# A change to a kernel

A Trainium2 kernel in raw Bass. Each change is traced through the code before it is run; then its result is given, and at the end why.

## The inputs

From the reference program:

~~~python
kernel_name = 'mk_xattn_ffn_d1_seqx_r8_f7d8eb'
~~~

The reference program's inputs, by name, type and shape:

~~~text
x: float32 [32, 56, 128]
ctx_1024: float32 [32, 1500, 128]
mask_BxSxS2_bf1: bool [32, 56, 1500]
L0_xattn_Wk: float32 [128, 128]
L0_xattn_bk: float32 [128]
L0_xattn_Wq: float32 [128, 128]
L0_xattn_bq: float32 [128]
L0_xattn_Wv: float32 [128, 128]
L0_xattn_bv: float32 [128]
L0_xattn_Wo: float32 [128, 128]
L0_xattn_bo: float32 [128]
L0_ffn_gate_w: float32 [128, 8]
L0_ffn_gate_b: float32 [8]
L0_ffn_w1: float32 [8, 128, 512]
L0_ffn_b1: float32 [8, 512]
L0_ffn_w2: float32 [8, 512, 128]
L0_ffn_b2: float32 [8, 128]
~~~

## The kernel

This version passes the check below. Parts that the changes do not touch are left out, as marked.

~~~python
from contextlib import ExitStack
import numpy as np
import concourse.bass as bass
from concourse import mybir
B, S, S2, D = 32, 56, 1500, 128
H, HD = 16, 8
E, FF, TOP_K = 8, 512, 2
CAP = int(1.25 * B * S / E)
SLOT_TILES, SLOT_TILE = 3, 96
SLOTS = SLOT_TILE * SLOT_TILES
PAD = 64
PAIRS = B // 2
GP = 2
GROUPS = PAIRS // GP
GT = GP * 2 * PAD
UNITS = 2 * PAIRS
KEYS = S + 1
HP = H // 2
# ... lines 19 to 35 stand in the diff
WQK = WQK_TOKEN + PAIRS
WVO_GATE, WVO_GB, WVO_BO = 2 * D, 2 * D + E, 2 * D + E + GP * E
WVO = WVO_BO + D
SCALE = float(1.0 / np.sqrt(np.float32(HD)))
def act_order():
    uses = [("k", 0), ("norm", 0), ("q", 0), ("norm", 1), ("qk", 1)]
# ... lines 42 to 54 left out
def wait(eng, sem, value):
    if value <= 0:
        return
    eng.wait_ge(sem, value)
def hold(eng, passed):
    eng.sem_inc(passed, 1)
def build(nc, x, ctx_t, ctx, mask, wqk, wvo, consts_b, w1, b1, w2, b2, out):
    f32, bf16, i32, u8 = mybir.dt.float32, mybir.dt.bfloat16, mybir.dt.int32, mybir.dt.uint8
    ALU, ACT, X = mybir.AluOpType, mybir.ActivationFunctionType, mybir.AxisListType.X
    add, sub, mult = ALU.add, ALU.subtract, ALU.mult
    with ExitStack() as stack:
        def sb(name, shape, dt=f32):
            return stack.enter_context(nc.sbuf_tensor(name, shape, dt))
        def sem(name):
            return stack.enter_context(nc.semaphore(name))
# ... lines 70 to 75 stand in the diff
        cb = sb("cb", [128, CB], bf16)
        ident_b, before, valid = cb[:, 0:128], cb[:, CB_BEFORE:CB_BEFORE + 128], cb[:, CB_VALID:CB_VALID + 128]
        causal, base_row, one_row_b = cb[:, CB_CAUSAL:CB_CAUSAL + S], cb[0:1, CB_BASE:CB_BASE + GP * E], cb[0:1, CB_ONE:CB]
        wqk_s = sb("wqk_s", [128, WQK])
        bk_s, bv_s = wqk_s[:, 2 * D + 1:2 * D + 2], wqk_s[:, 2 * D + 2:2 * D + 3]
        last_slot, head_of = wqk_s[:, WQK_LAST:WQK_LAST + E], wqk_s[:, WQK_HEAD:WQK_HEAD + HALF]
        expert_no, token = wqk_s[:, WQK_EXPERT:WQK_EXPERT + E], wqk_s[:, WQK_TOKEN:WQK]
        bqs = sb("bqs", [128, 1])
        minus_half, minus_one = sb("minus_half", [128, GP]), sb("minus_one", [128, GP])
        one_row = sb("one_row", [1, 128])
        wvo_s = sb("wvo_s", [128, WVO])
        bo_s = wvo_s[:, WVO_BO:WVO]
        b1_s = sb("b1_s", [128, E, FC])
        b2_s = sb("b2_s", [128, E, D])
        xs = sb("xs", [128, PAIRS, D])
        x2 = sb("x2", [128, PAIRS, D])
        ctxT = sb("ctxT", [128, B, 2, PAD])
        m8 = sb("m8", [128, PAIRS, S], u8)
        mc = sb("mc", [128, PAIRS, S], bf16)
        some = sb("some", [128, PAIRS], bf16)
        bias = sb("bias", [128, PAIRS, PAD], bf16)
        rows_kept = sb("rows_kept", [1, 1])
        all_gone = sb("all_gone", [1, 1], i32)
        key_sum = sb("key_sum", [128, D])
        keys_c = sb("keys_c", [128, KCH, D])
# ... lines 101 to 107 stand in the diff
        keys = [sb(f"keys{i}", [128, GT]) for i in range(2)]
        head_keys = [sb(f"head_keys{i}", [128, HALF, GT]) for i in range(2)]
        vals = [sb(f"vals{i}", [128, 2 * GP, HP, VW]) for i in range(2)]
        row_max = sb("row_max", [128, GP, H])
        probs = [sb(f"probs{p}", [128, H, PAD]) for p in range(GP)]
# ... lines 113 to 116 left out
        stat2, mv2 = sb("stat2", [128, GP, 6]), [sb(f"mv2_{i}", [128, GP, 2]) for i in range(2)]
        ve2, rs2 = sb("ve2", [128, GP]), sb("rs2", [128, GP])
        rec = [sb(f"rec{i}", [128, GP, REC]) for i in range(RECS)]
        xn2T = sb("xn2T", [128, GT])
        top = sb("top", [128, GP, E])
        top_i = sb("top_i", [128, GP, E], mybir.dt.uint32)
# ... lines 123 to 130 left out
        slot_i = [sb(f"slot_i{i}", [128, TOP_K, GP], i32) for i in range(2)]
        w1_s = sb("w1_s", [128, E, FF])
        w2_s = sb("w2_s", [128, E, FC, D])
        xg = sb("xg", [SLOT_TILE, E, SLOT_TILES, REC])
        xgT = [sb(f"xgT{i}", [128, SLOTS]) for i in range(2)]
        hid = [sb(f"hid{i}", [128, FC, SLOTS]) for i in range(2)]
# ... lines 137 to 174 stand in the diff
            return ring_b[RING[kind, t] % 2]
        def filled(kind, t):
            return RING[kind, t] + 1
        def post(kind, t):
            return post_b[POST[kind, t] % 2]
        def posted(kind, t):
            return POST[kind, t] + 1
        def tile_in(sems, t):
            return sems[min(t, 2)]
        def keys_copied(t):
            return 16 * H * len(range(2 if t % 2 == 0 else 1, t + 1, 2))
        def down(e, t):
# ... lines 187 to 192 stand in the diff
            sp.dma_start(ctxT[:, 0:2 * GP], ctx_t[:, 0:2 * GP]).then_inc(ctx_in[0], 16)
            sp.dma_start(xs[:, GP:2 * GP, :], x[:, GP:2 * GP, :]).then_inc(x_in[1], 16)
            sp.dma_start(ctxT[:, 2 * GP:4 * GP], ctx_t[:, 2 * GP:4 * GP]).then_inc(ctx_in[1], 16)
            sp.dma_start(xs[:, 2 * GP:, :], x[:, 2 * GP:, :]).then_inc(x_in[2], 16)
            sp.dma_start(ctxT[:, 4 * GP:], ctx_t[:, 4 * GP:]).then_inc(ctx_in[2], 16)
            def spread_keys(t):
                sp.wait_ge(ring_ev, filled("qk", t))
                wait(sp, score_d, GP * (t - 1))
                if t == 1:
                    sp.wait_ge(heads_clear, 1)
                for half in range(2):
                    for h in range(HALF):
                        rows = slice(PAD * half + HD * h, PAD * half + HD * (h + 1))
# ... lines 206 to 222 stand in the diff
            gp.memset(ident[:], 0.0).then_inc(const_step, 1)
            gp.memset(minus_half[:], -0.5).then_inc(const_step, 1)
            pool.wait_ge(const_step, 2)
            gp.affine_select(out=ident[:], in_=ident[:], compare_op=ALU.not_equal, fill=1.0, base=0,
                             pattern=[[-1, 128]], channel_multiplier=1).then_inc(ident_done, 1)
            gp.memset(minus_one[:], -1.0).then_inc(const_step, 1)
            gp.memset(mean[:], 0.0).then_inc(const_step, 1)
            gp.memset(earlier[:], 0.0).then_inc(earlier_d, 1)
            for i in range(2):
                gp.memset(vals[i][:], 0.0).then_inc(vals_clear, 1)
            def power1(t):
# ... lines 234 to 247 stand in the diff
                with pool.If(flag > 0):
                    gp.memset(key_sum[:], 0.0).then_inc(slow_step, 1)
                    quarters = ctx.rearrange("b (w c k) d -> (b w) c k d", w=KQ, k=KCH)
                    with pool.Fori(0, N_KCH) as c:
                        pool.wait_ge(slow_step, c * KCH + 1)
                        pool.dma_start(keys_c[:], quarters[:, c]).then_inc(slow_dma, 16)
                        pool.wait_ge(slow_dma, c * 16 + 16)
                        hold(pool, passed["pool"])
                        with pool.Fori(0, KCH) as k:
                            pool.wait_ge(slow_step, c * KCH + k + 1)
                            gp.tensor_tensor(key_sum[:], key_sum[:], keys_c[:, k, :], add).then_inc(slow_step, 1)
                    pool.wait_ge(slow_step, N_KCH * KCH + 1)
                    pool.dma_start(sums_d, key_sum[:]).then_inc(slow_dma, 16)
                    pool.wait_ge(slow_dma, 16 * N_KCH + 16)
                    pool.dma_start(quarter[:], sums_d.rearrange("(b w) d -> b w d", w=KQ)).then_inc(slow_dma, 16)
                    pool.wait_ge(slow_dma, 16 * N_KCH + 32)
                    for w in range(KQ):
                        gp.tensor_tensor(mean[:], mean[:], quarter[:, w, :], add).then_inc(slow_step, 1)
                        pool.wait_ge(slow_step, N_KCH * KCH + 2 + w)
# ... lines 267 to 279 stand in the diff
                wait(pool, xn2_d, GP * t)
                gp.tensor_tensor(rs2[:], ve2[:], minus_half[:], ALU.pow).then_inc(rs2_d, 1)
            def weigh(t):
                pool.wait_ge(onehot_d, t + 1)
                pool.wait_ge(ratio_d, t + 1)
                wait(pool, weigh_d, t)
                gp.tensor_scalar(den[:], ratio[:], 1.0, None, add).then_inc(weigh_step, 1)
                pool.wait_ge(weigh_step, 4 * t + 1)
                gp.tensor_tensor(weight[:, 0, :], den[:], minus_one[:], ALU.pow).then_inc(weigh_step, 1)
                pool.wait_ge(weigh_step, 4 * t + 2)
                gp.tensor_tensor(weight[:, 1, :], weight[:, 0, :], ratio[:], mult).then_inc(weigh_step, 1)
                pool.wait_ge(weigh_step, 4 * t + 3)
                gp.tensor_tensor(shares[:], onehot[:], weight[:].unsqueeze(3).broadcast_to([128, TOP_K, GP, E]), mult)\
                    .then_inc(weigh_step, 1)
                pool.wait_ge(weigh_step, 4 * t + 4)
                gp.tensor_tensor(rec[t % RECS][:, :, WEIGHT:WEIGHT + E], shares[:, 0], shares[:, 1], add).then_inc(weigh_d, 1)
            def count(t):
                pool.wait_ge(post_d, posted("rank", t))
                for p in range(GP):
                    pool.wait_ge(earlier_d, GP * t + p + 1)
# ... lines 300 to 305 stand in the diff
                hold(pool, passed["pool"])
                if t == 0:
                    pool.wait_ge(slots_cleared, 16)
                for p in range(GP):
                    for k in range(TOP_K):
                        gp.indirect_dma_start(
# ... lines 312 to 363 stand in the diff
        def _(act):
            sc = nc.scalar
            act.dma_start(wqk_s[:], wqk).then_inc(wqk_in, 16)
# ... lines 367 to 372 stand in the diff
                return sc.activation(queries[t % 2][:], ring(kind, t)[:, 0:GT], ACT.Identity, bias=bqs[:], scale=SCALE)
            def empty_keys(kind, t, first):
                act.wait_ge(ring_d, filled(kind, t))
# ... lines 376 to 382 stand in the diff
            def empty_qk(t):
                empty_queries("qk", t)
                empty_keys("qk", t, GT).then_inc(ring_ev, 1)
            def empty_norm(t):
                act.wait_ge(ring_d, filled("norm", t))
                if t:
                    act.wait_ge(ring_d, filled("qk" if t > 1 else "q", t - 1))
                sc.activation(xnT[:], ring("norm", t)[:, 0:GT], ACT.Copy).then_inc(ring_ev, 1)
            def empty_v(t):
# ... lines 392 to 396 left out
                for j in range(2):
                    half = slice(PAD * j, PAD * (j + 1))
                    last = sc.activation(vals[t % 2][half, :, :, (HD + 1) * j:(HD + 1) * j + HD],
# ... lines 400 to 412 left out
            def exponential(u):
                if not 0 <= u < UNITS:
                    return
                act.wait_ge(sub_d, u + 1)
                heads = probs[u // 2 % GP][:, HALF * (u % 2):HALF * (u % 2 + 1), 0:KEYS]
                sc.activation(heads, heads, ACT.Exp).then_inc(exp_d, 1)
            def evacuate(u):
# ... lines 420 to 423 left out
                if n >= 2:
                    act.wait_ge(post_d, posted("mix", n - 2))
                sc.activation(probsT[n % GP][:, 4 * i:4 * i + 4, :].rearrange("a h q -> a (h q)"), probT_b[i][:],
                              ACT.Copy).then_inc(probT_ev, 1)
            def ratios(t):
                act.wait_ge(gap_d, t + 1)
                wait(act, weigh_d, t)
# ... lines 431 to 443 stand in the diff
                evacuate(4 * (g - 1) + 3)
                if 0 <= g + 2 < GROUPS:
                    empty_qk(g + 2)
                if 0 <= g - 2 < GROUPS:
                    empty_moe(g - 2)
                if 0 <= g + 3 < GROUPS:
                    empty_norm(g + 3)
                exponential(4 * g + 2)
                evacuate(4 * g)
                if 0 <= g - 1 < GROUPS:
                    empty_y(g - 1)
                if 0 <= g - 2 < GROUPS:
                    ratios(g - 2)
# ... lines 457 to 467 stand in the diff
                    act.dma_start(w1_s[:], w1v).then_inc(w1_in, 16)
                if g == 3:
                    act.dma_start(w2_s[:], w2v).then_inc(w2_in, 16)
            act.wait_ge(wb_in, 32)
            def expert(e, i):
                act.wait_ge(xgT_d, e + 1)
                sc.activation(xgT[i][:], bank[4 + i][:, 0:SLOTS], ACT.Copy).then_inc(xgT_ev, 1)
                for f in (0, 2):
                    act.wait_ge(up_d, FC * e + f + 1)
                    sc.activation(hid[i][:, f, :], bank[f][:, 0:SLOTS], ACT.Relu, bias=b1_s[:, e, f:f + 1])\
# ... lines 478 to 483 stand in the diff
            def stats(first, tiles, stat, mv, stat_d, mv_d, done):
                for p in range(GP):
                    ve.bn_stats(stat[:, p, :], tiles[:, first + p, :]).then_inc(stat_d, 1)
                dve.wait_ge(stat_d, done + GP)
                hold(dve, passed["dve"])
                for p in range(GP):
                    ve.bn_aggr(mv[:, p, :], stat[:, p, :]).then_inc(mv_d, 1)
# ... lines 491 to 533 stand in the diff
                n, i = u // 2, u % 2
                p = n % GP
                heads = score_b[i][:].rearrange("q (h k) -> q h k", k=PAD)[:, :, 0:KEYS]
                rows = row_max[:, p, HALF * i:HALF * (i + 1)]
                dve.wait_ge(score_d, n + 1)
                ve.reduce_max(rows, heads, X).then_inc(max_d, 1)
                wait(dve, probT_d, u - 3)
                dve.wait_ge(max_d, u + 1)
                ve.tensor_tensor(probs[p][:, HALF * i:HALF * (i + 1), 0:KEYS], heads,
                                 rows.unsqueeze(2).broadcast_to([128, HALF, KEYS]), sub).then_inc(sub_d, 1)
            def divide(n):
# ... lines 545 to 549 left out
                if t:
                    dve.wait_ge(ring_d, filled("y", t - 1))
                ve.tensor_tensor(y[:, p, :].rearrange("q (h d) -> q h d", d=HD), heads[:, :, 0:HD],
                                 rden[:, p, :].unsqueeze(2).broadcast_to([128, H, HD]), mult).then_inc(post_read, 1)
            def residual(t):
                dve.wait_ge(xbo_d, t + 1)
                dve.wait_ge(post_d, posted("wo", t))
# ... lines 557 to 567 stand in the diff
                hold(dve, passed["dve"])
                for p in range(GP):
                    ve.max(top[:, p, :], gates[:, E * p:E * (p + 1)]).then_inc(top_d, 1)
                dve.wait_ge(top_d, GP * (t + 1))
                hold(dve, passed["dve"])
                for p in range(GP):
                    last = ve.max_index(top_i[:, p, :], top[:, p, :], gates[:, E * p:E * (p + 1)])
                last.then_inc(post_read, 1)
# ... lines 576 to 581 stand in the diff
                                 .broadcast_to([128, TOP_K, GP, E]), ALU.is_equal).then_inc(onehot_d, 1)
                dve.wait_ge(onehot_d, t + 1)
                wait(dve, earlier_d, GP * t + 1)
                ve.tensor_tensor(taken[:], onehot[:, 0], onehot[:, 1], add).then_inc(taken_d, 1)
            def slots(t):
                dve.wait_ge(post_d, posted("rank", t))
# ... lines 588 to 598 left out
                with nc.allow_low_precision(reason="slots are whole numbers, summed in float32"):
                    ve.reduce_sum(slot_i[t % 2][:], slot_k[:], X).then_inc(slot_d, 1)
            def mean_column(batches, last):
                dve.wait_ge(post_d, posted("mean", 0))
                n = batches.stop - batches.start
                step = ve.tensor_copy(ctxT[:, batches, :, S], post("mean", 0)[:, batches].unsqueeze(2).broadcast_to([128, n, 2]))
                step.then_inc(meanT_ev, 1)
# ... lines 606 to 632 stand in the diff
                    statistics1(g + 3)
                if 0 <= g - 2 < GROUPS:
                    divide(GP * (g - 2) + 1)
                if 0 <= g - 3 < GROUPS:
                    choose(g - 3)
            def expert(e, i):
                for f in (1, 3):
                    dve.wait_ge(up_d, FC * e + f + 1)
# ... lines 641 to 648 stand in the diff
                    .then_inc(b2w_d, 1)
                dve.wait_ge(b2w_d, e + 1)
                for t in range(SLOT_TILES):
                    dve.wait_ge(down_d, SLOT_TILES * e + (t + 1 if e == E - 1 else SLOT_TILES))
                    ve.scalar_tensor_tensor(ow[i][:, t, :], down(e, t), xg[:, e, t, WEIGHT + e:WEIGHT + e + 1], b2w[:, t, :],
                                            mult, add).then_inc(ow_d, 1)
# ... lines 655 to 660 stand in the diff
            def take_ring(kind, t):
                wait(pe, ring_ev, RING[kind, t] - 1)
                return ring(kind, t)
            def take_post(kind, t):
                wait(pe, post_read, POST[kind, t] - 1)
                return post(kind, t)
            def transposes(to, tiles):
                for p in range(GP):
                    last = tr(to[:, 128 * p:128 * (p + 1)], tiles[:, p, 0:D], ident[:])
# ... lines 670 to 673 left out
            def norm(t):
# ... lines 675 to 687 left out
            def values(t):
# ... lines 689 to 692 left out
                for b in range(2 * GP):
                    last = mm(to[:, D * b:D * (b + 1)], ctxT[:, 2 * GP * t + b].rearrange("c j k -> c (j k)"),
# ... lines 695 to 702 left out
            def scores_begin(n):
# ... lines 704 to 708 left out
                if n == GP:
                    pe.wait_ge(bias_late, 1)
                    pe.wait_ge(bias_gone, 1)
                lay_bias(n, 0)
            def scores(n):
                if not 0 <= n < PAIRS:
                    return
# ... lines 716 to 722 stand in the diff
                lay_bias(n, 1)
                for j in range(2):
                    first = 128 * (n % GP) + PAD * j
                    for i in range(2):
                        lanes = slice(HALF * HD * i, HALF * HD * (i + 1))
                        last = mm(score_heads(i)[PAD * j:PAD * (j + 1)], queries[t % 2][lanes, first:first + PAD],
# ... lines 729 to 731 left out
            def transpose_probs(u):
# ... lines 733 to 739 left out
                for h in range(4):
                    hp = 4 * i + h
                    last = tr(probT_b[i][:, 128 * h:128 * (h + 1)],
                              probs[p][:, 2 * hp:2 * hp + 2, :].rearrange("q h k -> q (h k)"), ident[:])
                last.then_inc(probT_d, 1)
            def mix(n):
# ... lines 746 to 751 left out
                for hp in range(HP):
                    for j in range(2):
                        last = mm(to[PAD * j:PAD * (j + 1), VW * hp:VW * (hp + 1)],
# ... lines 755 to 763 left out
            def output(t):
                pe.wait_ge(ring_ev, filled("y", t))
                to = take_post("wo", t)
                for p in range(GP):
                    last = mm(to[:, 128 * p:128 * (p + 1)], yT[:, 128 * p:128 * (p + 1)], wvo_s[:, D:2 * D],
                              start=True, stop=True)
                last.then_inc(post_d, 1)
            def gate(t):
# ... lines 772 to 775 left out
                for p in range(GP):
                    last = mm(to[:, E * p:E * (p + 1)], xn2T[:, 128 * p:128 * (p + 1)],
# ... lines 778 to 833 left out
            def transpose_slots(e, i):
                pe.wait_ge(xg_in[e], 16)
                wait(pe, xgT_ev, e - 1)
                for t in range(SLOT_TILES):
                    last = tr(bank[4 + i][:, SLOT_TILE * t:SLOT_TILE * (t + 1)], xg[:, e, t, 0:D],
                              ident[0:SLOT_TILE, 0:SLOT_TILE])
                last.then_inc(xgT_d, 1)
            def expert(e, i):
# ... lines 842 to 854 left out
                if e < E - 1:
                    for f in range(FC):
                        pe.wait_ge(hid_v if f % 2 else hid_a, 2 * e + 1 + f // 2)
                        for t in range(SLOT_TILES):
                            last = mm(down(e, t), hid[i][:, f, SLOT_TILE * t:SLOT_TILE * (t + 1)], w2_s[:, e, f, :],
# ... lines 860 to 919 left out
~~~

## The check

Each version is built for the chip and then run in the instruction-level simulator with its race detector on. The run must end, and the outputs must be finite and agree with the reference within bounds. A version can fail by a data race, a semaphore race, a deadlock, NaN or inf, wrong values, a read of memory that it has not written, or a refusal by the build. The simulator fills memory that was never written with NaN and refuses most reads of bytes that still belong to an earlier tile.

## Change 1, to the kernel above

~~~diff
--- before.py
+++ after.py
@@ -19,17 +19,17 @@
 HALF = H // 2
 VW = 2 * (HD + 1)
 FC = FF // 128
-WEIGHT, TOKEN = D, D + E
-REC = D + E + 1
+WEIGHT, TOKEN, LOWER = D, D + E, D + E + 1
+REC = D + E + 2
 RECS = 3
-N_OUT = PAIRS * 128
+N_DST = TOP_K * PAIRS * 128
 FAR = 8192.0
 GONE = -1.0e30
-OUT_CHUNKS = [(0, 4), (4, 6), (6, GROUPS)]
+CHUNKS = [(n, 4) for n in range(0, PAIRS, 4)]
 KQ = 4
 KCH = 25
 N_KCH = S2 // KQ // KCH
-WARM_START, WARM_SLOTS = 14, 20
+WARM_START, WARM_SLOTS = 11, 20
 CB_BEFORE, CB_VALID, CB_CAUSAL, CB_BASE, CB_ONE = 128, 256, 384, 384 + S, 384 + S + GP * E
 CB = CB_ONE + 128
 WQK_LAST, WQK_HEAD, WQK_EXPERT, WQK_TOKEN = 2 * D + 3, 2 * D + 3 + E, 2 * D + 3 + E + HALF, 2 * D + 3 + 2 * E + HALF
@@ -70,6 +70,7 @@
         def dram(name, shape, dt=f32):
             return nc.dram_tensor(name, shape, dt, kind="Internal").ap()
         slots_d = dram("slots_d", (E * SLOTS, REC))
+        choice_d = dram("choice_d", (N_DST, D))
         sums_d = dram("sums_d", (KQ * B, D))
         ident = sb("ident", [128, 128])
         warm = sb("warm", [128, 512], bf16)
@@ -101,7 +102,7 @@
         quarter = sb("quarter", [B, KQ, D])
         mean = sb("mean", [B, D])
         stat1, mv1 = sb("stat1", [128, GP, 6]), [sb(f"mv1_{i}", [128, GP, 2]) for i in range(2)]
-        ve1, rs1 = sb("ve1", [128, GP]), sb("rs1", [128, GP])
+        ve1, rs1, nb1 = (sb(n, [128, GP]) for n in ("ve1", "rs1", "nb1"))
         xn = sb("xn", [128, GP, D])
         xnT = sb("xnT", [128, GT])
         queries = [sb(f"queries{i}", [128, GT]) for i in range(2)]
@@ -137,38 +138,47 @@
         b2w = sb("b2w", [SLOT_TILE, SLOT_TILES, D])
         ow = [sb(f"ow{i}", [SLOT_TILE, SLOT_TILES, D]) for i in range(2)]
         dst_i = [sb(f"dst_i{i}", [SLOT_TILE, SLOT_TILES], i32) for i in range(2)]
+        upper = sb("upper", [SLOT_TILE, SLOT_TILES])
         zeros = sb("zeros", [128, E * SLOTS // 128, REC])
+        chosen = sb("chosen", [128, TOP_K, PAIRS, D])
         bank = [stack.enter_context(nc.psum_tensor(f"bank{i}", [128, 512], f32)) for i in range(8)]
         score_b, probT_b, ring_b, post_b = bank[0:2], bank[2:4], bank[4:6], bank[6:8]
         x_in = [sem(f"x_in{i}") for i in range(3)]
         ctx_in = [sem(f"ctx_in{i}") for i in range(3)]
         wqk_in, mask_in, wvo_in, wb_in, consts_in = (sem(n) for n in ("wqk_in", "mask_in", "wvo_in", "wb_in", "consts_in"))
         mean_done, meanT_ev, slow_dma, slow_step = (sem(n) for n in ("mean_done", "meanT_ev", "slow_dma", "slow_step"))
-        slots_cleared, zeros_done, empties_done = (sem(n) for n in ("slots_cleared", "zeros_done", "empties_done"))
-        passed = {n: sem(f"passed_{n}") for n in ("dve", "pool")}
+        slots_cleared, choices_cleared, zeros_done, empties_done = (
+            sem(n) for n in ("slots_cleared", "choices_cleared", "zeros_done", "empties_done"))
+        passed = {n: sem(f"passed_{n}") for n in ("dve", "pool", "act")}
         const_step, warm_done, one_done, bias_step, bias_done, bias_late, bias_gone, probs_clear, vals_clear = (
             sem(n) for n in ("const_step", "warm_done", "one_done", "bias_step", "bias_done", "bias_late", "bias_gone",
                              "probs_clear", "vals_clear"))
+        table_in = sem("table_in")
         ident_done, keys_clear, heads_clear = sem("ident_done"), sem("keys_clear"), sem("heads_clear")
         flag_step, flag_done, bqs_done = (sem(n) for n in ("flag_step", "flag_done", "bqs_done"))
-        stat1_d, mv1_d, ve1_d, rs1_d, xn_d, xbo_d = (sem(n) for n in ("stat1_d", "mv1_d", "ve1_d", "rs1_d", "xn_d", "xbo_d"))
+        stat1_d, mv1_d, ve1_d, rs1_d, nb1_d, xn_d, xbo_d = (
+            sem(n) for n in ("stat1_d", "mv1_d", "ve1_d", "rs1_d", "nb1_d", "xn_d", "xbo_d"))
         ring_d, ring_ev, post_d, post_read = (sem(n) for n in ("ring_d", "ring_ev", "post_d", "post_read"))
-        first_keys_d = sem("first_keys_d")
+        first_keys_d, second_keys_d = sem("first_keys_d"), sem("second_keys_d")
         head_keys_in = [sem(f"head_keys_in{i}") for i in range(2)]
         score_d, max_d, sub_d, exp_d = (sem(n) for n in ("score_d", "max_d", "sub_d", "exp_d"))
         probT_d, probT_ev, rden_d, y_d = (sem(n) for n in ("probT_d", "probT_ev", "rden_d", "y_d"))
         stat2_d, mv2_d, ve2_d, rs2_d, xn2_d = (sem(n) for n in ("stat2_d", "mv2_d", "ve2_d", "rs2_d", "xn2_d"))
-        top_d, onehot_d, gap_d, ratio_d, weigh_step, weigh_d, taken_d, earlier_d, place, slot_d, token_d = (
+        top_d, onehot_d, gap_d, ratio_d, weigh_step, weigh_d, taken_d, earlier_d, place, slot_d, token_d, lower_d = (
             sem(n) for n in ("top_d", "onehot_d", "gap_d", "ratio_d", "weigh_step", "weigh_d", "taken_d", "earlier_d", "place",
-                             "slot_d", "token_d"))
+                             "slot_d", "token_d", "lower_d"))
         disp_out = [sem(f"disp_out{i}") for i in range(RECS)]
-        w1_in, w2_in, x2_out = sem("w1_in"), sem("w2_in"), sem("x2_out")
+        w1_in, w2_in = sem("w1_in"), sem("w2_in")
         xg_in = [sem(f"xg_in{e}") for e in range(E)]
         xgT_d, xgT_ev, up_d, hid_a, hid_v = (sem(n) for n in ("xgT_d", "xgT_ev", "up_d", "hid_a", "hid_v"))
-        down_d, b2w_d, dst_d, ow_d, comb_out = (sem(n) for n in ("down_d", "b2w_d", "dst_d", "ow_d", "comb_out"))
+        down_d, b2w_d, upper_d, dst_d, ow_d = (sem(n) for n in ("down_d", "b2w_d", "upper_d", "dst_d", "ow_d"))
+        comb_out = [sem(f"comb_out{i}") for i in range(2)]
+        lower_in = sem("lower_in")
+        upper_in = [sem(f"upper_in{c}") for c in range(len(CHUNKS))]
+        lower_add, out_d, out_out = (sem(n) for n in ("lower_add", "out_d", "out_out"))
         block = stack.enter_context(nc.Block())
         slots_v = slots_d.rearrange("(e t p) r -> e p t r", t=SLOT_TILES, p=SLOT_TILE)
-        out_rows = out.rearrange("p n d -> (p n) d")
+        choice_v = choice_d.rearrange("(k p n) d -> p k n d", k=TOP_K, p=128)
         w1v = w1.rearrange("e d f -> d e f")
         w2v = w2.rearrange("e (f p) d -> p e f d", p=128)
         def ring(kind, t):
@@ -187,6 +197,13 @@
             if e == E - 1:
                 return bank[(4, 5, 7)[t]][0:SLOT_TILE, 0:D]
             return bank[6 + e % 2][0:SLOT_TILE, D * t:D * (t + 1)]
+        def load_upper(eng, c):
+            n, size = CHUNKS[c]
+            eng.dma_start(chosen[:, 1, n:n + size], choice_v[:, 1, n:n + size]).then_inc(upper_in[c], 16)
+        def store(eng, c):
+            n, size = CHUNKS[c]
+            eng.wait_ge(out_d, c + 1)
+            eng.dma_start(out[:, n:n + size, :], x2[:, n:n + size, :]).then_inc(out_out, 16)
         @block.sync
         def _(sp):
             sp.dma_start(xs[:, 0:GP, :], x[:, 0:GP, :]).then_inc(x_in[0], 16)
@@ -206,17 +223,22 @@
                         sp.dma_start(head_keys[t % 2][rows, h, :], keys[t % 2][rows, :]).then_inc(head_keys_in[t % 2], 16)
             for t in range(1, GROUPS):
                 spread_keys(t)
-            for first, last in OUT_CHUNKS:
-                sp.wait_ge(post_read, posted("wo", last - 1))
-                sp.dma_start(out[:, GP * first:GP * last, :], x2[:, GP * first:GP * last, :]).then_inc(x2_out, 16)
             for i in range(RECS):
                 uses = len(range(i, GROUPS, RECS))
                 sp.wait_ge(disp_out[i], 16 * TOP_K * GP * uses)
             for e in range(E):
                 sp.dma_start(xg[:, e], slots_v[e]).then_inc(xg_in[e], 16)
-            sp.wait_ge(x2_out, 16 * len(OUT_CHUNKS))
+            sp.wait_ge(comb_out[0], 16 * SLOT_TILES * 4)
+            sp.wait_ge(comb_out[1], 16 * SLOT_TILES * 3)
+            sp.dma_start(chosen[:, 0], choice_v[:, 0]).then_inc(lower_in, 16)
+            sp.wait_ge(comb_out[1], 16 * SLOT_TILES * 4)
+            for c in (0, 2):
+                load_upper(sp, c)
+            for c in (0, 2):
+                store(sp, c)
+            sp.wait_ge(out_out, 16 * len(CHUNKS))
             sp.wait_ge(slots_cleared, 16)
-            sp.wait_ge(comb_out, 16 * SLOT_TILES * E)
+            sp.wait_ge(choices_cleared, 16 * TOP_K)
         @block.gpsimd
         def _(pool):
             gp = nc.gpsimd
@@ -234,14 +256,6 @@
                 pool.wait_ge(ve1_d, t + 1)
                 wait(pool, xn_d, GP * t)
                 gp.tensor_tensor(rs1[:], ve1[:], minus_half[:], ALU.pow).then_inc(rs1_d, 1)
-            def normalise(t):
-                pool.wait_ge(rs1_d, t + 1)
-                if t:
-                    pool.wait_ge(ring_d, filled("norm", t - 1))
-                hold(pool, passed["pool"])
-                for p in range(GP):
-                    gp.tensor_scalar(xn[:, p, :], xs[:, GP * t + p, :], mv1[t % 2][:, p, 0:1], rs1[:, p:p + 1], sub, mult)\
-                        .then_inc(xn_d, 1)
             def means():
                 pool.wait_ge(flag_done, 1)
                 flag = pool.value_load(all_gone[0:1, 0:1], min_val=0, max_val=1)
@@ -267,13 +281,8 @@
                     gp.tensor_scalar(mean[:], mean[:], 1.0 / S2, None, mult).then_inc(slow_step, 1)
                     pool.wait_ge(slow_step, N_KCH * KCH + 2 + KQ)
                 pool.sem_inc(mean_done, 1)
-            def records(t):
-                pool.wait_ge(rs2_d, t + 1)
+            def add_tokens(t):
                 wait(pool, disp_out[t % RECS], 16 * TOP_K * GP * (t // RECS))
-                hold(pool, passed["pool"])
-                for p in range(GP):
-                    gp.tensor_scalar(rec[t % RECS][:, p, 0:D], x2[:, GP * t + p, :], mv2[t % 2][:, p, 0:1], rs2[:, p:p + 1],
-                                     sub, mult).then_inc(xn2_d, 1)
                 gp.tensor_copy(rec[t % RECS][:, :, TOKEN], token[:, GP * t:GP * (t + 1)]).then_inc(token_d, 1)
             def power2(t):
                 pool.wait_ge(ve2_d, t + 1)
@@ -300,6 +309,7 @@
                     gp.tensor_tensor(earlier[:], earlier[:], taken[:, p, :], add).then_inc(earlier_d, 1)
             def scatter(t):
                 pool.wait_ge(xn2_d, GP * (t + 1))
+                pool.wait_ge(lower_d, t + 1)
                 pool.wait_ge(token_d, t + 1)
                 pool.wait_ge(weigh_d, t + 1)
                 pool.wait_ge(slot_d, t + 1)
@@ -312,52 +322,47 @@
                             out=slots_d, out_offset=bass.IndirectOffsetOnAxis(ap=slot_i[t % 2][:, k, p:p + 1], axis=0),
                             in_=rec[t % RECS][:, p, :], in_offset=None, bounds_check=E * SLOTS - 1,
                             oob_is_err=False).then_inc(disp_out[t % RECS], 16)
+            def add_bo(t):
+                gp.tensor_tensor(x2[:, GP * t:GP * (t + 1), :], xs[:, GP * t:GP * (t + 1), :],
+                                 bo_s.unsqueeze(1).broadcast_to([128, GP, D]), add).then_inc(xbo_d, 1)
+            gp.memset(head_keys[1][:], 0.0).then_inc(heads_clear, 1)
             power1(0)
-            normalise(0)
-            pool.wait_ge(wqk_in, 16)
-            pool.wait_ge(ring_ev, filled("k", 0))
-            gp.tensor_tensor(head_keys[0][:, :, 128:GT], keys[0][:, 128:GT].unsqueeze(1).broadcast_to([128, HALF, 128]),
-                             head_of.unsqueeze(2).broadcast_to([128, HALF, 128]), mult).then_inc(first_keys_d, 1)
             power1(1)
-            gp.memset(head_keys[1][:], 0.0).then_inc(heads_clear, 1)
-            for g in range(-1, GROUPS + 4):
-                if 0 <= g - 3 < GROUPS:
-                    records(g - 3)
-                if 0 <= g + 2 < GROUPS:
-                    normalise(g + 2)
-                if g == -1:
-                    means()
+            gp.memset(chosen[:, 0], 0.0).then_inc(empties_done, 1)
+            means()
+            power1(2)
+            gp.memset(zeros[:], 0.0).then_inc(zeros_done, 1)
+            pool.wait_ge(zeros_done, 1)
+            gp.memset(zeros[:, :, TOKEN], FAR).then_inc(empties_done, 1)
+            pool.wait_ge(wvo_in, 16)
+            for i in range(3):
+                pool.wait_ge(x_in[i], 16)
+            for g in range(GROUPS + 4):
                 if 0 <= g - 4 < GROUPS:
                     scatter(g - 4)
                 if 0 <= g - 3 < GROUPS:
-                    weigh(g - 3)
+                    power2(g - 3)
+                    add_tokens(g - 3)
                 if 0 <= g + 3 < GROUPS:
                     power1(g + 3)
+                if 0 <= g - 3 < GROUPS:
+                    weigh(g - 3)
                 if 0 <= g - 3 < GROUPS - 1:
                     count(g - 3)
-                if 0 <= g - 2 < GROUPS:
-                    power2(g - 2)
-                if g == -1:
-                    gp.memset(zeros[:], 0.0).then_inc(zeros_done, 1)
-                    pool.wait_ge(zeros_done, 1)
-                    gp.memset(zeros[:, :, TOKEN], FAR).then_inc(empties_done, 1)
-                    pool.wait_ge(wvo_in, 16)
-                if 0 <= g < GROUPS:
-                    pool.wait_ge(tile_in(x_in, g), 16)
-                    gp.tensor_tensor(x2[:, GP * g:GP * (g + 1), :], xs[:, GP * g:GP * (g + 1), :],
-                                     bo_s.unsqueeze(1).broadcast_to([128, GP, D]), add).then_inc(xbo_d, 1)
+                if g < 3:
+                    for t in range(3 * g, min(3 * g + 3, GROUPS)):
+                        add_bo(t)
             def send(e, i):
                 if e == 0:
-                    pool.wait_ge(x2_out, 16 * len(OUT_CHUNKS))
-                wait(pool, comb_out, 16 * SLOT_TILES * e)
+                    pool.wait_ge(choices_cleared, 16 * TOP_K)
                 pool.wait_ge(dst_d, e + 1)
                 for t in range(SLOT_TILES):
                     pool.wait_ge(ow_d, SLOT_TILES * e + t + 1)
                     hold(pool, passed["pool"])
                     gp.indirect_dma_start(
-                        out=out_rows, out_offset=bass.IndirectOffsetOnAxis(ap=dst_i[i][:, t:t + 1], axis=0),
-                        in_=ow[i][:, t, :], in_offset=None, bounds_check=N_OUT - 1, oob_is_err=False,
-                        compute_op=add).then_inc(comb_out, 16)
+                        out=choice_d, out_offset=bass.IndirectOffsetOnAxis(ap=dst_i[i][:, t:t + 1], axis=0),
+                        in_=ow[i][:, t, :], in_offset=None, bounds_check=N_DST - 1,
+                        oob_is_err=False).then_inc(comb_out[i], 16)
             for e in range(E):
                 send(e, e % 2)
         @block.scalar
@@ -367,6 +372,15 @@
             act.dma_start(m8[:], mask).then_inc(mask_in, 16)
             act.dma_start(cb[:], consts_b).then_inc(consts_in, 16)
             act.dma_start(wvo_s[:], wvo).then_inc(wvo_in, 16)
+            act.wait_ge(one_done, 1)
+            sc.activation(rows_kept[:], one_row[0:1, 0:1], ACT.Exp).then_inc(table_in, 1)
+            def normalise(t):
+                act.wait_ge(nb1_d, t + 1)
+                if t:
+                    act.wait_ge(ring_d, filled("norm", t - 1))
+                for p in range(GP):
+                    sc.activation(xn[:, p, :], xs[:, GP * t + p, :], ACT.Identity, bias=nb1[:, p:p + 1],
+                                  scale=rs1[:, p:p + 1]).then_inc(xn_d, 1)
             def empty_queries(kind, t):
                 act.wait_ge(ring_d, filled(kind, t))
                 wait(act, score_d, GP * (t - 1))
@@ -376,7 +390,9 @@
                 if t >= 3:
                     act.wait_ge(head_keys_in[t % 2], keys_copied(t - 2))
                 if t == 2:
-                    act.wait_ge(first_keys_d, 2)
+                    act.wait_ge(first_keys_d, 1)
+                    act.wait_ge(second_keys_d, 1)
+                    hold(act, passed["act"])
                 return sc.activation(keys[t % 2][:].rearrange("p (b k) -> p b k", k=PAD)[:, :, 0:S],
                                      ring(kind, t)[:, first:first + 2 * GP * S].rearrange("p (b k) -> p b k", k=S),
                                      ACT.Identity, bias=bk_s)
@@ -431,13 +447,21 @@
                 sc.activation(ratio[:], gap[:], ACT.Exp).then_inc(ratio_d, 1)
             act.wait_ge(keys_clear, 2)
             act.wait_ge(wqk_in, 16)
+            normalise(0)
             empty_keys("k", 0, 0).then_inc(ring_ev, 1)
             empty_norm(0)
             act.wait_ge(bqs_done, 1)
             empty_queries("q", 0).then_inc(ring_ev, 1)
+            act.wait_ge(ring_ev, filled("k", 0))
+            for h in range(HALF):
+                last = sc.activation(head_keys[0][:, h, 128:GT], keys[0][:, 128:GT], ACT.Copy, scale=head_of[:, h:h + 1])
+            last.then_inc(second_keys_d, 1)
+            normalise(1)
+            empty_norm(1)
             act.wait_ge(bias_step, 3)
             sc.activation(bias[:, GP:, 0:S], mc[:, GP:, :], ACT.Copy, bias=GONE, scale=-GONE).then_inc(bias_late, 1)
-            empty_norm(1)
+            exponential(0)
+            normalise(2)
             for g in range(-1, GROUPS + 2):
                 if 0 <= g < GROUPS:
                     empty_v(g)
@@ -457,11 +481,16 @@
                 evacuate(4 * g + 1)
                 exponential(4 * g + 3)
                 evacuate(4 * g + 2)
-                exponential(4 * g + 4)
+                if g >= 0:
+                    exponential(4 * g + 4)
                 exponential(4 * g + 5)
+                if 0 <= g + 4 < GROUPS:
+                    normalise(g + 4)
                 if g == 0:
-                    act.wait_ge(empties_done, 1)
+                    act.wait_ge(empties_done, 2)
                     act.dma_start(slots_d.rearrange("(p a) r -> p a r", p=128), zeros[:]).then_inc(slots_cleared, 16)
+                    for k in range(TOP_K):
+                        act.dma_start(choice_v[:, k], chosen[:, 0]).then_inc(choices_cleared, 16)
                     act.dma_start(b1_s[:], b1).then_inc(wb_in, 16)
                 if g == 1:
                     act.dma_start(b2_s[:], b2.partition_broadcast(128).rearrange("p (e d) -> p e d", e=E)).then_inc(wb_in, 16)
@@ -478,6 +507,11 @@
                         .then_inc(hid_a, 1)
             for e in range(E):
                 expert(e, e % 2)
+            act.wait_ge(comb_out[1], 16 * SLOT_TILES * 4)
+            for c in (1, 3):
+                load_upper(act, c)
+            for c in (1, 3):
+                store(act, c)
         @block.vector
         def _(dve):
             ve = nc.vector
@@ -491,43 +525,20 @@
                 dve.wait_ge(mv_d, done + GP)
             def statistics1(t):
                 dve.wait_ge(tile_in(x_in, t), 16)
-                wait(dve, xn_d, GP * (t - 1))
                 hold(dve, passed["dve"])
                 stats(GP * t, xs, stat1, mv1[t % 2], stat1_d, mv1_d, GP * t)
                 wait(dve, rs1_d, t)
                 ve.tensor_scalar(ve1[:], mv1[t % 2][:, :, 1], 1e-5, None, add).then_inc(ve1_d, 1)
+            def shift1(t):
+                dve.wait_ge(rs1_d, t + 1)
+                wait(dve, xn_d, GP * t)
+                ve.scalar_tensor_tensor(nb1[:], mv1[t % 2][:, :, 0], -1.0, rs1[:], mult, mult).then_inc(nb1_d, 1)
             def keep(tiles, step):
                 n = tiles.stop - tiles.start
                 ve.tensor_tensor(mc[:, tiles, :], m8[:, tiles, :], causal.unsqueeze(1).broadcast_to([128, n, S]), mult)\
                     .then_inc(bias_step, 1)
                 dve.wait_ge(bias_step, step + 1)
                 ve.reduce_max(some[:, tiles], mc[:, tiles, :], X).then_inc(bias_step, 1)
-            ve.memset(warm[:], 1.0).then_inc(warm_done, 1)
-            for i in range(2):
-                ve.memset(keys[i][:], 0.0).then_inc(keys_clear, 1)
-            ve.memset(one_row[:], 1.0).then_inc(one_done, 1)
-            for p in range(GP):
-                ve.memset(probs[p][:, :, KEYS:PAD], 0.0).then_inc(probs_clear, 1)
-            statistics1(0)
-            dve.wait_ge(wqk_in, 16)
-            ve.tensor_scalar(bqs[:], wqk_s[:, 2 * D:2 * D + 1], SCALE, None, mult).then_inc(bqs_done, 1)
-            dve.wait_ge(ring_ev, filled("k", 0))
-            ve.tensor_tensor(head_keys[0][:, :, 0:128], keys[0][:, 0:128].unsqueeze(1).broadcast_to([128, HALF, 128]),
-                             head_of.unsqueeze(2).broadcast_to([128, HALF, 128]), mult).then_inc(first_keys_d, 1)
-            dve.wait_ge(mask_in, 16)
-            dve.wait_ge(consts_in, 16)
-            keep(slice(0, GP), 0)
-            ve.tensor_scalar(bias[:, 0:GP, 0:S], mc[:, 0:GP, :], -1.0, -GONE, add, mult).then_inc(bias_done, 1)
-            dve.wait_ge(bias_step, 2)
-            ve.tensor_scalar(bias[:, 0:GP, S], some[:, 0:GP], GONE, None, mult).then_inc(bias_done, 1)
-            keep(slice(GP, PAIRS), 2)
-            dve.wait_ge(bias_step, 4)
-            ve.tensor_scalar(bias[:, GP:, S], some[:, GP:], GONE, None, mult).then_inc(bias_gone, 1)
-            statistics1(1)
-            dve.wait_ge(post_d, posted("kept", 0))
-            ve.reduce_sum(rows_kept[:], post("kept", 0)[0:1, 0:PAIRS], X).then_inc(post_read, 1)
-            dve.wait_ge(post_read, posted("kept", 0))
-            ve.tensor_scalar(all_gone[:], rows_kept[:], B * S - 0.5, None, ALU.is_lt).then_inc(flag_done, 1)
             def softmax(u):
                 if not 0 <= u < UNITS:
                     return
@@ -557,11 +568,17 @@
                 tiles = x2[:, GP * t:GP * (t + 1), :].rearrange("q p d -> q (p d)")
                 ve.tensor_tensor(tiles, tiles, post("wo", t)[:, 0:GT], add).then_inc(post_read, 1)
                 dve.wait_ge(post_read, posted("wo", t))
-                wait(dve, xn2_d, GP * (t - 1))
                 hold(dve, passed["dve"])
                 stats(GP * t, x2, stat2, mv2[t % 2], stat2_d, mv2_d, GP * t)
                 wait(dve, rs2_d, t)
                 ve.tensor_scalar(ve2[:], mv2[t % 2][:, :, 1], 1e-5, None, add).then_inc(ve2_d, 1)
+            def records(t):
+                dve.wait_ge(rs2_d, t + 1)
+                wait(dve, disp_out[t % RECS], 16 * TOP_K * GP * (t // RECS))
+                hold(dve, passed["dve"])
+                for p in range(GP):
+                    ve.tensor_scalar(rec[t % RECS][:, p, 0:D], x2[:, GP * t + p, :], mv2[t % 2][:, p, 0:1], rs2[:, p:p + 1],
+                                     sub, mult).then_inc(xn2_d, 1)
             def choose(t):
                 gates = post("gate", t)
                 dve.wait_ge(post_d, posted("gate", t))
@@ -576,6 +593,7 @@
                 wait(dve, ratio_d, t)
                 ve.tensor_tensor(gap[:], top[:, :, 1], top[:, :, 0], sub).then_inc(gap_d, 1)
                 dve.wait_ge(post_read, posted("gate", t))
+                ve.tensor_tensor(rec[t % RECS][:, :, LOWER], top_i[:, :, 0], top_i[:, :, 1], ALU.min).then_inc(lower_d, 1)
                 wait(dve, weigh_d, t)
                 ve.tensor_tensor(onehot[:], expert_no.unsqueeze(1).unsqueeze(1).broadcast_to([128, TOP_K, GP, E]),
                                  top_i[:, :, 0:TOP_K].rearrange("q p k -> q k p").unsqueeze(3)
@@ -606,27 +624,66 @@
                 if last:
                     dve.wait_ge(meanT_ev, 2)
                     dve.sem_inc(post_read, 1)
-            for g in range(-1, GROUPS + 4):
+            ve.memset(warm[:], 1.0).then_inc(warm_done, 1)
+            ve.memset(one_row[:], 1.0).then_inc(one_done, 1)
+            for i in range(2):
+                ve.memset(keys[i][:], 0.0).then_inc(keys_clear, 1)
+            for p in range(GP):
+                ve.memset(probs[p][:, :, KEYS:PAD], 0.0).then_inc(probs_clear, 1)
+            dve.wait_ge(vals_clear, 2)
+            for i in range(2):
+                ve.memset(vals[i][0:PAD, :, :, HD], 1.0)
+                last = ve.memset(vals[i][PAD:128, :, :, VW - 1], 1.0)
+            last.then_inc(vals_clear, 1)
+            statistics1(0)
+            dve.wait_ge(wqk_in, 16)
+            ve.tensor_scalar(bqs[:], wqk_s[:, 2 * D:2 * D + 1], SCALE, None, mult).then_inc(bqs_done, 1)
+            shift1(0)
+            dve.wait_ge(mask_in, 16)
+            dve.wait_ge(consts_in, 16)
+            keep(slice(0, GP), 0)
+            ve.tensor_scalar(bias[:, 0:GP, 0:S], mc[:, 0:GP, :], -1.0, -GONE, add, mult).then_inc(bias_done, 1)
+            dve.wait_ge(bias_step, 2)
+            ve.tensor_scalar(bias[:, 0:GP, S], some[:, 0:GP], GONE, None, mult).then_inc(bias_done, 1)
+            dve.wait_ge(ring_ev, filled("k", 0))
+            ve.tensor_tensor(head_keys[0][:, :, 0:128], keys[0][:, 0:128].unsqueeze(1).broadcast_to([128, HALF, 128]),
+                             head_of.unsqueeze(2).broadcast_to([128, HALF, 128]), mult).then_inc(first_keys_d, 1)
+            statistics1(1)
+            keep(slice(GP, PAIRS), 2)
+            dve.wait_ge(bias_step, 4)
+            ve.tensor_scalar(bias[:, GP:, S], some[:, GP:], GONE, None, mult).then_inc(bias_gone, 1)
+            shift1(1)
+            softmax(0)
+            dve.wait_ge(post_d, posted("kept", 0))
+            ve.reduce_sum(rows_kept[:], post("kept", 0)[0:1, 0:PAIRS], X).then_inc(post_read, 1)
+            dve.wait_ge(post_read, posted("kept", 0))
+            ve.tensor_scalar(all_gone[:], rows_kept[:], B * S - 0.5, None, ALU.is_lt).then_inc(flag_done, 1)
+            softmax(1)
+            statistics1(2)
+            shift1(2)
+            dve.wait_ge(ctx_in[0], 16)
+            dve.wait_ge(ctx_in[1], 16)
+            mean_column(slice(0, 4 * GP), False)
+            statistics1(3)
+            softmax(2)
+            softmax(3)
+            shift1(3)
+            dve.wait_ge(ctx_in[2], 16)
+            mean_column(slice(4 * GP, B), True)
+            statistics1(4)
+            for g in range(2, GROUPS + 4):
                 softmax(4 * (g - 1))
                 softmax(4 * (g - 1) + 1)
-                if g == -1:
-                    dve.wait_ge(vals_clear, 2)
-                    for i in range(2):
-                        ve.memset(vals[i][0:PAD, :, :, HD], 1.0)
-                        last = ve.memset(vals[i][PAD:128, :, :, VW - 1], 1.0)
-                    last.then_inc(vals_clear, 1)
-                    dve.wait_ge(ctx_in[0], 16)
-                    dve.wait_ge(ctx_in[1], 16)
-                    mean_column(slice(0, 4 * GP), False)
-                if g == 1:
-                    dve.wait_ge(ctx_in[2], 16)
-                    mean_column(slice(4 * GP, B), True)
                 if 0 <= g - 3 < GROUPS:
                     residual(g - 3)
+                if 0 <= g + 2 < GROUPS:
+                    shift1(g + 2)
                 if 0 <= g - 4 < GROUPS:
                     slots(g - 4)
                 softmax(4 * (g - 1) + 2)
                 softmax(4 * (g - 1) + 3)
+                if 0 <= g - 3 < GROUPS:
+                    records(g - 3)
                 if 0 <= g - 2 < GROUPS:
                     divide(GP * (g - 2))
                 if 0 <= g + 3 < GROUPS:
@@ -641,8 +698,11 @@
                     ve.tensor_scalar(hid[i][:, f, :], bank[f][:, 0:SLOTS], b1_s[:, e, f:f + 1], 0.0, add, ALU.max)\
                         .then_inc(hid_v, 1)
                 dve.wait_ge(xg_in[e], 16)
-                wait(dve, comb_out, 16 * SLOT_TILES * (e - 1))
-                ve.tensor_copy(dst_i[i][:], xg[:, e, :, TOKEN]).then_inc(dst_d, 1)
+                wait(dve, comb_out[i], 16 * SLOT_TILES * (e // 2))
+                ve.tensor_scalar(upper[:], xg[:, e, :, LOWER], e - 0.5, float(PAIRS * 128), ALU.is_lt, mult)\
+                    .then_inc(upper_d, 1)
+                dve.wait_ge(upper_d, e + 1)
+                ve.tensor_tensor(dst_i[i][:], upper[:], xg[:, e, :, TOKEN], add).then_inc(dst_d, 1)
                 wait(dve, ow_d, SLOT_TILES * e)
                 ve.tensor_tensor(b2w[:], b2_s[0:SLOT_TILE, e, :].unsqueeze(1).broadcast_to([SLOT_TILE, SLOT_TILES, D]),
                                  xg[:, e, :, WEIGHT + e].unsqueeze(2).broadcast_to([SLOT_TILE, SLOT_TILES, D]), mult)\
@@ -655,6 +715,15 @@
             dve.wait_ge(wb_in, 32)
             for e in range(E):
                 expert(e, e % 2)
+            dve.wait_ge(lower_in, 16)
+            for c, (n, size) in enumerate(CHUNKS):
+                tiles = x2[:, n:n + size, :]
+                ve.tensor_tensor(tiles, tiles, chosen[:, 0, n:n + size, :], add).then_inc(lower_add, 1)
+            for c, (n, size) in enumerate(CHUNKS):
+                dve.wait_ge(upper_in[c], 16)
+                dve.wait_ge(lower_add, c + 1)
+                tiles = x2[:, n:n + size, :]
+                ve.tensor_tensor(tiles, tiles, chosen[:, 1, n:n + size, :], add).then_inc(out_d, 1)
         @block.tensor
         def _(pe):
             mm, tr = nc.tensor.matmul, nc.tensor.transpose
@@ -716,7 +785,7 @@
                 t = n // GP
                 if t == 0:
                     pe.wait_ge(ring_ev, filled("q", 0))
-                    pe.wait_ge(first_keys_d, n + 1)
+                    pe.wait_ge(second_keys_d if n else first_keys_d, 1)
                 elif n % GP == 0:
                     pe.wait_ge(ring_ev, filled("qk", t))
                     pe.wait_ge(head_keys_in[t % 2], keys_copied(t))
~~~

### Trace

1. The diff, hunk by hunk.
 - Constants: REC becomes 138 with a LOWER column; N_DST = 4096; CHUNKS has four entries; WARM_START is 11.
 - New DRAM `choice_d` [4096, 128]; new SBUF `nb1`, `upper` and `chosen` [128, 2, 16, 128].
 - Semaphores: `comb_out` becomes two; `second_keys_d`, `nb1_d`, `lower_d`, `lower_in`, `upper_in[c]`, `out_d`, `out_out`, `table_in` and `choices_cleared` are added; `x2_out` goes.
 - SP: the early store of x2 goes; loads of `choice_d` and stores of `out` are added.
 - Pool: `normalise` and the arithmetic of `records` leave; `chosen[:, 0]` is zeroed; `send` scatters to `choice_d` without accumulation.
 - ACT: `normalise`, half of `head_keys[0]`, the clears of `choice_d`, two loads and two stores.
 - DVE: `shift1`, `records`, LOWER, `upper`, a reordered prologue and the final adds.
 - PE: pair 1 waits on `second_keys_d`.

2. First norm. `shift1(t)` writes `nb1 = mean * -1 * rs1`, and ACT computes `xs*rs1 + nb1`, which equals `(xs-mean)*rs1`. Could rs1 be overwritten early? `power1(t+1)` waits `xn_d` at 2(t+1), which normalise(t) reaches after `nb1_d` t+1, so after shift1(t). `nb1` itself is guarded by `wait(dve, xn_d, GP * t)`. The dropped `xn_d` wait in statistics1 protected mv1; its readers are now statistics1 and shift1, both on DVE, and shift1(t-2) precedes statistics1(t) in that queue (0,0,1,1,2,2,3,3,4, then shift 4, statistics 5), so the `stat_d` wait in stats, ahead of `bn_aggr`, covers them. Closed.

3. Trip counts. normalise: 0, 1, 2, then g+4 for g=-1..3 gives 3..7. power1: 0, 1, 2, then 3..7. statistics1: 0..4, then g=2..4 gives 5..7. shift1: 0..3, then g=2..5 gives 4..7. add_bo: 0-2, 3-5, 6-7. Each runs once for all eight groups.

4. Does the reordered prologue lock up? DVE's softmax(0) waits `score_d` 1 before the flag is computed; Pool's means() waits the flag; ACT's exponential(0) precedes normalise(2). shift1(2) needs power1(2), which follows means(), whose flag needs softmax(0). This is acyclic if PE issues scores(0) without first needing the mean or norm(2). PE's main order is left out, so nothing printed closes a cycle. shift1(3) needs power1(3) at Pool g=0, which needs normalise(2), reached after exponential(0).

5. `rows_kept` is written by the warming Exp on ACT and later by DVE's reduce_sum, and `table_in` is never waited on in the printed lines. DVE waited `ring_ev` filled("k", 0) earlier, an increment from a later ACT instruction. The Trainium skill's page on PSUM states that ScalarE's queue is strict FIFO. The pair is ordered.

6. `head_keys[0][:, :, 128:GT]` is written by ACT after `act.wait_ge(ring_ev, filled("k", 0))`, with a per-partition scale from `wqk_s`. PE waits `second_keys_d` for n=1, and keys[0] is rewritten at t=2 only after both key semaphores. Closed.

7. Records and LOWER. records(t) waits `disp_out` for the scatter three groups back, and choose(t), later in the same DVE iteration, writes LOWER after `post_read` covers `max_index`. scatter waits `lower_d`, `xn2_d`, `token_d` and `weigh_d`. The cross waits for group t: residual, power2 (Pool), records, choose, weigh; scatter(g-4) needs slots(g-4), which stands before records(g-3). No cycle.

8. Values. For expert e, `upper = (LOWER < e-0.5) * 2048`; the row is k*2048 + token, matching "(k p n) d". The lower expert lands in k=0 and the higher in k=1, with unique rows. An empty slot gives at least 8192, above the bound 4095. Dropped tokens keep the zero written by the two clears, and `send` waits `choices_cleared` 32 first. Arithmetic is sound.

9. Buffer reuse in the expert phase. DVE for e waits `comb_out[i]` at 48*(e//2): e=6 waits `comb_out[0]` 144 (experts 0, 2, 4) and e=7 waits `comb_out[1]` 144 (experts 1, 3, 5). So dst_i and ow are free. SP's wait of 144 on `comb_out[1]` cannot be met by expert 7's increments, since its scatter follows `dst_d` 8, which follows 144.

10. The lower load. SP waits `comb_out[0]` 192 and `comb_out[1]` 144, then reads `choice_v[:, 0]` while expert 7's scatters may be writing. Expert 7 is always the higher of a distinct pair, so its rows are in k=1. The bytes are disjoint, though the scatter's out operand is named as all of `choice_d`.

11. The upper load. Writers of k=1 rows are experts 1..7, so the even experts 2, 4, 6 (`comb_out[0]`) are among them. SP's `load_upper` for chunks 0 and 2 follows `comb_out[0]` 192 and `comb_out[1]` 192: complete. ACT has only:
 `act.wait_ge(comb_out[1], 16 * SLOT_TILES * 4)`
 followed by `load_upper(act, c)` for chunks 1 and 3. Does `comb_out[1]` at 192 imply that expert 6's three scatters have landed?
 - Expert 7's send waits `dst_d` 8 and `ow_d` 24. `dst_d` 8 needs `comb_out[1]` 144, which covers experts 1, 3, 5.
 - The last DVE wait on `comb_out[0]` is 144, at e=6, which covers experts 0, 2, 4.
 - `comb_out[0]` at 192 is waited on only by SP, and nothing ACT waits on comes from SP after that point.
 So expert 6's scatter is ordered before ACT's load only by having been issued earlier on Pool's queue. The Trainium skill's DMA page says that two DMAs through the same engine or queue are not ordered in their writes and that the completion semaphore is the order available. Expert 6's writes to rows 2048 + p*16 + n with n in 4..7 or 12..15 meet ACT's read of those rows unordered. Tokens with expert 6 as the higher choice are ordinary.

12. Does a later wait repair it? DVE's final adds wait `lower_in`, which follows SP's `comb_out[0]` 192, but that orders the add, not ACT's load that has already read DRAM. It stays open.

13. Final adds and stores. `lower_add` c+1 precedes the second add of each chunk; `store` waits `out_d` c+1; SP waits `out_out` 64. `chosen[:, 0]` is reloaded after `choices_cleared` through send. Closed.

14. Weighing. The arithmetic, counts and printed waits hold, apart from step 11: ACT reads `choice_d` without waiting for expert 6's scatters, a missing order on every schedule. It shows as a race unless the detector takes Pool's queue as completing in order, or ignores indirect rows. Step 10 is a lesser risk of the same class, and the unseen PE order leaves a small chance of deadlock. The forecast is a data race on `choice_d`.

Verdict before the run: it fails with a data race (chance of passing: 32 in 100).

### Result

The version passed the check.

## Why change 1 passed

A near version failed with a semaphore race:

~~~text
SemaphoreRace: PE (I-2131) waits for semaphore $149 first_keys_d >= 1, which can be met by DVE (I-1251) (incremented it to 1) and also by Activation (I-802) (incremented it to 2): on hardware the wait may pass after either.
~~~

From that version to this one:

~~~diff
--- before.py
+++ after.py
@@ -160,5 +160,5 @@
             sem(n) for n in ("stat1_d", "mv1_d", "ve1_d", "rs1_d", "nb1_d", "xn_d", "xbo_d"))
         ring_d, ring_ev, post_d, post_read = (sem(n) for n in ("ring_d", "ring_ev", "post_d", "post_read"))
-        first_keys_d = sem("first_keys_d")
+        first_keys_d, second_keys_d = sem("first_keys_d"), sem("second_keys_d")
         head_keys_in = [sem(f"head_keys_in{i}") for i in range(2)]
         score_d, max_d, sub_d, exp_d = (sem(n) for n in ("score_d", "max_d", "sub_d", "exp_d"))
@@ -391,5 +391,6 @@
                     act.wait_ge(head_keys_in[t % 2], keys_copied(t - 2))
                 if t == 2:
-                    act.wait_ge(first_keys_d, 2)
+                    act.wait_ge(first_keys_d, 1)
+                    act.wait_ge(second_keys_d, 1)
                     hold(act, passed["act"])
                 return sc.activation(keys[t % 2][:].rearrange("p (b k) -> p b k", k=PAD)[:, :, 0:S],
@@ -455,5 +456,5 @@
             for h in range(HALF):
                 last = sc.activation(head_keys[0][:, h, 128:GT], keys[0][:, 128:GT], ACT.Copy, scale=head_of[:, h:h + 1])
-            last.then_inc(first_keys_d, 1)
+            last.then_inc(second_keys_d, 1)
             normalise(1)
             empty_norm(1)
@@ -670,4 +671,5 @@
             dve.wait_ge(ctx_in[2], 16)
             mean_column(slice(4 * GP, B), True)
+            statistics1(4)
             for g in range(2, GROUPS + 4):
                 softmax(4 * (g - 1))
@@ -784,5 +786,5 @@
                 if t == 0:
                     pe.wait_ge(ring_ev, filled("q", 0))
-                    pe.wait_ge(first_keys_d, n + 1)
+                    pe.wait_ge(second_keys_d if n else first_keys_d, 1)
                 elif n % GP == 0:
                     pe.wait_ge(ring_ev, filled("qk", t))
~~~

The tight place is `head_keys[0]`, whose halves are filled by two engines. DVE writes columns 0:128 and increments `first_keys_d`; ACT writes `128:GT` and increments `second_keys_d`. PE waits with `pe.wait_ge(second_keys_d if n else first_keys_d, 1)`, so each wait can be met only by the writer of the half it reads. At t == 2 ACT waits for both.

The near version put both increments on `first_keys_d`. Its message says that PE's wait for 1 can be met by DVE (I-1251) or by Activation (I-802). No printed line orders DVE's fill before ACT's: each starts after `ring_ev` has reached `filled("k", 0)`. Had ACT come first, PE could have read columns 0:128 before DVE wrote them; that outcome was not run. The deciding rule is in the message: one threshold must not be open to being met by either of two unordered increments.

The same diff also adds `statistics1(4)`. Without it `shift1(4)` would wait for an `rs1_d` of 5 that `power1(4)`, itself waiting for a `ve1_d` of 5, could not give; that is a second fault of the near version, a stall, and not the one its message reports.

The kernel before change 1 also shared `first_keys_d`, between DVE and Pool, and passed; no printed line shows why.

The late loads drew no report either. ACT's `act.wait_ge(comb_out[1], 16 * SLOT_TILES * 4)` follows expert 7's last scatter, behind expert 6's on Pool's queue.

The trace in hindsight. Step 11 went wrong. It took `act.wait_ge(comb_out[1], 16 * SLOT_TILES * 4)` as saying nothing about expert 6 and cited only the DMA page's rule that two DMAs' writes are unordered. The same page says more: on SWDGE all 16 engines post the +1, whatever the shape, and each +1 is strongly ordered, landing after every earlier write from that SDMA engine, across its queues. The 192 needs all 16 increments of each of expert 7's scatters, which `send` issues after expert 6's. By inference expert 6's rows have then landed; the weaker case on that page is a k = 1 HWDGE DMA. How the simulator's detector orders the pair is not shown, and its pass does not settle the chip.

Step 12's "It stays open", step 14's "a missing order on every schedule" and the forecast of a data race on `choice_d` fall with it. Step 6 reached the right line but closed it without asking why two semaphores are needed, although both increments stand in the diff.

To carry over. When two engines fill halves of one buffer, check that each wait's threshold can be met only by the writer of the half it reads. Before calling an earlier SWDGE scatter unordered, check whether a later scatter's full count on the same queue already covers it.
